# A change to a kernel

A Trainium2 kernel in raw Bass. Each change is traced through the code before it is run; then its result is given, and at the end why.

## The inputs

From the reference program:

~~~python
kernel_name = 'mk_perceiver_d2_seqx_r4_526a19'
~~~

The reference program's inputs, by name, type and shape:

~~~text
x: float32 [16, 64, 256]
ctx_1024: float32 [16, 256, 256]
fside_BxSxS2_0: float32 [16, 64, 256]
mask_BxSxS2_ik1: int32 [16, 64, 256]
L0_xattn_wq_k: float32 [256, 256]
L0_xattn_wq_b: float32 [256]
L0_xattn_wk_k: float32 [256, 256]
L0_xattn_wk_b: float32 [256]
L0_xattn_wv_k: float32 [256, 256]
L0_xattn_wv_b: float32 [256]
L0_xattn_wo_k: float32 [256, 256]
L0_xattn_wo_b: float32 [256]
L0_attn_Wq: float32 [256, 256]
L0_attn_bq: float32 [256]
L0_attn_Wk: float32 [256, 256]
L0_attn_bk: float32 [256]
L0_attn_Wv: float32 [256, 256]
L0_attn_bv: float32 [256]
L0_attn_Wr: float32 [256, 512]
L0_attn_br: float32 [512]
L0_attn_Wo: float32 [256, 256]
L0_attn_bo: float32 [256]
L0_ffn_gate_w: float32 [8, 256]
L0_ffn_gate_b: float32 [8]
L0_ffn_expert_w: float32 [8, 256, 256]
L0_ffn_expert_b: float32 [8, 256]
L1_xattn_W_q: float32 [256, 256]
L1_xattn_b_q: float32 [256]
L1_xattn_W_k: float32 [256, 256]
L1_xattn_b_k: float32 [256]
L1_xattn_W_v: float32 [256, 256]
L1_xattn_b_v: float32 [256]
L1_xattn_W_o: float32 [256, 256]
L1_xattn_b_o: float32 [256]
L1_attn_a_params: float32 [128]
L1_attn_B_w: float32 [256, 256]
L1_attn_C_w: float32 [256, 256]
L1_attn_D: float32 [256]
L1_ffn_norm1_w: float32 [256]
L1_ffn_Wq: float32 [256, 256]
L1_ffn_Wk: float32 [256, 64]
L1_ffn_Wv: float32 [256, 64]
L1_ffn_Wo: float32 [256, 256]
L1_ffn_norm2_w: float32 [256]
L1_ffn_router_w: float32 [256, 8]
L1_ffn_router_b: float32 [8]
L1_ffn_W1: float32 [8, 256, 1024]
L1_ffn_b1: float32 [8, 1024]
L1_ffn_W2: float32 [8, 256, 1024]
L1_ffn_b2: float32 [8, 1024]
L1_ffn_W3: float32 [8, 1024, 256]
L1_ffn_b3: float32 [8, 256]
~~~

## The kernel

This version passes the check below. Parts that the changes do not touch are left out, as marked.

~~~python
from contextlib import ExitStack
import numpy as np
import concourse.bass as bass
from concourse import mybir
F32 = mybir.dt.float32
F16 = mybir.dt.float16
I32 = mybir.dt.int32
U32 = mybir.dt.uint32
ALU = mybir.AluOpType
ACT = mybir.ActivationFunctionType
AX = mybir.AxisListType
P = 128
SEQS, SEQ, D = 16, 64, 256
KEYS = 256
TOKENS = SEQS * SEQ
TILES = TOKENS // P
DC = D // P
HEADS, DH = 16, 16
PAIRS = HEADS // 2
ROT = 32
EXPERTS = 8
FF = 1024
FT = FF // P
CHUNK = 512
CHUNKS = TOKENS // CHUNK
PIECE = 512
PIECES = DC * 2 * FF // PIECE + FT * D // PIECE
BLOCK = 128
BLOCKS = (2 * TOKENS + EXPERTS * (BLOCK - 1)) // BLOCK
RING = 3
AHEAD = 8
# ... lines 32 to 34 left out
INNER_STEPS = TILES + 4
# ... lines 36 to 42 stand in the diff
    "xa1": {"wq": 512, "wk": 512, "wv": 512, "wo": 512, "bq": 2, "bk": 2, "bv": D, "bo": D},
# ... lines 44 to 50 stand in the diff
    def __init__(self, sem, base):
        self.sem, self.base = sem, base
def hold(eng, signal, n):
    if isinstance(n, int) and n <= 0:
        return
    eng.wait_ge(signal.sem, n + (signal.base + CREDIT))
def at_most(n, top):
    return min(n, top) if isinstance(n, int) else n
# ... lines 59 to 71 left out
        self.eng, self.sem, self.n = eng, sem, 0
    def link(self, ins):
        ins.then_inc(self.sem, 1)
        self.n += 1
        self.eng.wait_ge(self.sem, self.n)
    def mark(self, ins):
        ins.then_inc(self.sem, 1)
        self.n += 1
    def join(self):
        self.eng.wait_ge(self.sem, self.n)
    def restart(self):
        if self.n:
            self.join()
            self.eng.sem_clear(self.sem)
            self.n = 0
def build(nc, t):
    ctx = ExitStack()
    with ctx:
        def sb(name, cols, dt=F32):
            return ctx.enter_context(nc.sbuf_tensor(name, [P, cols], dt))
        def sem(name):
            return ctx.enter_context(nc.semaphore(name))
        W = {}
        arena = sb("arena", RING * PIECES * PIECE)
        taken = 0
        for pack, fields in PACKS.items():
# ... lines 98 to 108 left out
        def kc(ap, n):
            return ap.rearrange("p (c n) -> p c n", n=n)
        ident = W["const"]["ident"]
# ... lines 112 to 114 left out
        XT = xt_all[:, :].rearrange("p (c n) -> p c n", c=DC)
# ... lines 116 to 121 left out
        half = sb("half", 3)
        junk = sb("junk", D)
        probs = sb("probs", 2 * PAIRS * KEYS)
# ... lines 125 to 128 left out
        neg = sb("neg", 2 * KEYS)
        kbuf = sb("kbuf", 4 * 1024, F16)
        vbuf = sb("vbuf", 4 * 512, F16)
        qbuf = sb("qbuf", 4 * 2048, F16)
# ... lines 133 to 147 left out
        xs = sb("xs", 2 * DC * P)
# ... lines 149 to 154 left out
        blocks, keys, turns = q32, k32[:, 0:256], k32[:, 512:1024]
        counts = sb("counts", EXPERTS)
        bec = sb("bec", 2 * EXPERTS)
        top = sb("top", TILES * 8)
        topi = sb("topi", TILES * 8, U32)
        topf = sb("topf", TILES * 8)
# ... lines 161 to 167 stand in the diff
        wb = sb("wb", DC * D)
        cg = sb("cg", DC * D)
# ... lines 170 to 175 left out
        rowI = sb("rowI", P)
# ... lines 177 to 184 stand in the diff
        weight_cols = arena[:, :].bitcast(F16)
        piece_in = sb("piece_in", 2 * PIECE)
# ... lines 187 to 210 stand in the diff
        def signals(counts):
# ... lines 212 to 229 left out
        G = {
            "ln": signals(rows_turned),
            "xa0": signals({**cross_counts, **each(8 * SEQS, "masked powered"), "negated": SEQS}),
            "sa": signals({**inner_counts, **each(TILES, "r_projected r_taken biased")}),
            "ffn": signals({**rows_turned, **each(TILES, "projected resid"), "expert": 16 * CHUNKS,
                            "relued": 16 * CHUNKS, "added": 14 * CHUNKS}),
# ... lines 236 to 245 left out
        loaded = {a: (load_sems[name], 16 * len(of)) for name, of in loads.items() for a in of}
# ... lines 247 to 249 left out
            return 16 * (h + 1) + (16 * (SEQS // 2) if st == "xa1" else 0)
# ... lines 251 to 256 stand in the diff
        rows_in = [sem(f"rows_in{s}") for s in range(AHEAD)]
        rows_turned_, x_taken, hidden_done, silued, gated_done = (
            sem(n) for n in ("block_turned", "block_x", "block_hidden", "block_silu", "block_gated"))
        biases_split, chosen_, h_turned, hid_hi, hid_lo, out_taken = (
            sem(n) for n in ("biases_split", "block_chosen", "block_h_turned", "block_hid_hi", "block_hid_lo", "block_taken"))
        out_stored = [sem(f"out_stored{s}") for s in range(2)]
        fetch_done = [sem(f"fetch_done{s}") for s in range(TILES)]
        finished, cleared = sem("finished"), sem("cleared")
        dve_chain, pool_chain = sem("dve_chain"), sem("pool_chain")
        dve_passed, pool_passed, act_passed, sp_passed = (sem(e + "_passed") for e in ("dve", "pool", "act", "sp"))
        made = sem("made")
        prep_mm, prep_dve, prep_act = sem("prep_mm"), sem("prep_dve"), sem("prep_act")
# ... lines 269 to 271 left out
        def tile(ap, h):
            return ap[:, bass.ts(h, D)]
# ... lines 274 to 278 left out
        LA_PIECES = XA1_PIECES + 2 * (SEQS + 4)
        LA_EXTRA = EXPERTS * PIECES - LA_PIECES - INNER_STEPS
        w_parts, x_rows, y_rows = t["w_parts"], t["x_rows"], t["y_rows"]
        @block.sync
        def _(sp):
# ... lines 284 to 288 left out
            def load_context(st, b, s):
# ... lines 290 to 292 left out
                src = t["ctx"][bass.ds(b, 1), :, :].rearrange("b p n -> (b p) n")
                sp.dma_start(c, src).then_inc(ctx_loaded[s], 16)
            def load_mask(b, s):
                hold(sp, G["xa0"]["weighted"], 4 * (b - 1))
                sp.sem_inc(sp_passed, 1)
                hold(sp, G["xa0"]["negated"], b - 1)
                sp.sem_inc(sp_passed, 1)
                gsrc = t["gp"][bass.ds(b, 1), :, :].rearrange("b p n -> (b p) n")
                msrc = t["mask"][bass.ds(b, 1), :, :].rearrange("b p n -> (b p) n")
                for r in range(2):
                    q = slice(r * SEQ, (r + 1) * SEQ)
# ... lines 304 to 312 stand in the diff
            for name in ("xa1", "la", "moe"):
                sp.dma_start(W[name]["whole"], t[name]).then_inc(loaded[name][0], 16)
            def load_piece(c):
                if c < EXPERTS * PIECES:
                    if c >= 2:
                        sp.wait_ge(piece_split, c - 1)
                    sp.dma_start(piece_in[:, (c % 2) * PIECE:(c % 2 + 1) * PIECE], t["w"][c, :, :])\
                      .then_inc(piece_loaded[c % 2], 16)
            def pass_piece(c):
                sp.wait_ge(piece_split, c + 1)
                sp.dma_start(w_parts[c, :, :], piece_out[:, (c % 2) * 2 * PIECE:(c % 2 + 1) * 2 * PIECE])\
                  .then_inc(piece_stored[c % 2], 16)
                load_piece(c + 2)
# ... lines 326 to 334 stand in the diff
                pass_piece(c)
            for k in range(SEQS + 4):
                pass_piece(XA1_PIECES + 2 * k)
                pass_piece(XA1_PIECES + 2 * k + 1)
                if k + 2 < SEQS:
                    load_context("xa1", k + 2, k % 2)
            for c in range(LA_PIECES, EXPERTS * PIECES):
                pass_piece(c)
# ... lines 343 to 354 stand in the diff
                sp.sem_inc(weights_ready, 1)
            sp.wait_ge(routed, 2)
            for e in range(RING, EXPERTS):
                before = sp.value_load(ends_of[0:1, e - RING:e - RING + 1], min_val=0, max_val=BLOCKS)
                hold(sp, G["blocks"]["summed"], before)
                sp.sem_inc(sp_passed, 1)
                load_expert(e)
                sp.wait_ge(weights_in[e % RING], 16 * (e // RING + 1))
                sp.sem_inc(weights_ready, 1)
# ... lines 364 to 368 left out
        def _(pe):
# ... lines 370 to 520 left out
            def inner(st):
# ... lines 522 to 532 left out
                def tile_of_x(i, c):
                    return XT[:, c, i * P:(i + 1) * P]
# ... lines 535 to 621 left out
                def gate(i):
                    hold(pe, g["xt"], i + 1)
                    hold(pe, g["exped"], at_most(i + 4, TILES))
                    for c in range(DC):
                        last = pe.matmul(S[:, 768 + i * 8:768 + (i + 1) * 8], tile_of_x(i, c),
# ... lines 627 to 635 stand in the diff
                        gate(k - 5)
# ... lines 637 to 646 left out
                    if live(k, 2, TILES):
# ... lines 648 to 653 stand in the diff
                inner("sa")
            if "ffn" in RUN:
                g, w = G["ffn"], W["ffn"]
                pe.wait_ge(*loaded["ssm"])
                pe.wait_ge(*loaded["four"])
                pe.matmul(M[:, 8:9], W["four"]["sines"], W["ssm"]["a"], start=True, stop=True).then_inc(prep_mm, 1)
# ... lines 660 to 724 left out
                    last.then_inc(g["summed"].sem, 1)
# ... lines 726 to 740 left out
            if "rope" in RUN:
                g = G["rope"]
                def step(k, s, h):
                    hold(pe, g["roped"], k + 1)
                    hold(pe, g["xt"], k)
                    for c in range(DC):
                        last = pe.transpose(C[:, c * P:(c + 1) * P], rot[:, c * P:(c + 1) * P], ident)
                    last.then_inc(g["turned"].sem, 1)
# ... lines 749 to 781 stand in the diff
                if b >= 1:
# ... lines 783 to 787 left out
            def find_weights(b):
                e = pe.value_load(owner[0:1, b:b + 1], min_val=0, max_val=EXPERTS - 1)
                at = pe.value_load(place_of[0:1, b:b + 1], min_val=0, max_val=(RING - 1) * 2 * PIECES * PIECE)
                return e, weight_cols[:, bass.ds(at, 2 * PIECES * PIECE)]
            def hidden(b, e, weights):
                pe.wait_ge(chosen_, b + 1)
                if b >= 1:
                    pe.wait_ge(silued, 2 * b)
# ... lines 796 to 802 stand in the diff
                for j in range(4):
                    bank = S[:, j * 512:(j + 1) * 512]
                    for k in range(DC):
                        hi, lo = (block_x[:, b % 2, (2 * part + k) * P:(2 * part + k + 1) * P] for part in range(2))
                        o = (k * 4 + j) * 2 * PIECE
                        w_hi, w_lo = weights[:, o:o + PIECE], weights[:, o + PIECE:o + 2 * PIECE]
# ... lines 809 to 821 left out
            def down(b, weights):
# ... lines 823 to 835 stand in the diff
            pe.wait_ge(biases_split, 1)
# ... lines 837 to 849 left out
        def _(act):
# ... lines 851 to 858 left out
                   .then_inc(g["xt"].sem, 1)
# ... lines 860 to 944 left out
                                       ACT.Copy).then_inc(g["xt"].sem, 1)
# ... lines 946 to 1010 left out
            if "la" in RUN:
                inner("la", LA_SCALE)
# ... lines 1013 to 1020 stand in the diff
                    act.wait_ge(hidden_done, 2 * b - 2)
# ... lines 1022 to 1024 left out
            def take_sums(b):
# ... lines 1026 to 1028 left out
                act.activation(block_out[:, b % 2, :], block_sums, ACT.Copy).then_inc(out_taken, 1)
# ... lines 1030 to 1035 stand in the diff
            take_rows(0)
            for b in range(BLOCKS + 2):
                if b + 1 < BLOCKS:
                    take_rows(b + 1)
                if b < BLOCKS:
                    act.wait_ge(hidden_done, 2 * b + 1)
# ... lines 1042 to 1056 left out
        def _(pool):
# ... lines 1058 to 1096 left out
            def cross(st):
# ... lines 1098 to 1111 left out
                def step(k, s, h):
# ... lines 1113 to 1128 left out
                    chain.restart()
                skewed(pool, SEQS, 4, step)
# ... lines 1131 to 1136 stand in the diff
                        add_bias(g, k, w["bo"], prev["resid"])
                    if live(k, 3, TILES):
                        if st == "sa":
                            root_of_variance(g, k - 3)
                        else:
                            inverse_root(g, k - 3, 2, mv[:, 0:1], "squared", "rstd")
                            pool.tensor_tensor(tile(x, k - 3), tile(x, k - 3), tile(xn_all, k - 3), ALU.add)\
                                .then_inc(g["summed_up"].sem, 1)
                    if live(k, 4, TILES) and st == "la":
# ... lines 1146 to 1148 left out
                        pool.tensor_tensor(own[:, D:], xn[:, :], own[:, 0:D], ALU.subtract).then_inc(g["row_lo"].sem, 1)
                    if st == "sa":
                        pieces = range(2 * k, 2 * k + 2)
                    else:
                        first = LA_PIECES + k + min(k, LA_EXTRA)
# ... lines 1154 to 1160 stand in the diff
                inner("sa")
            if "ffn" in RUN:
                def times(out, a, b):
                    return pool.tensor_tensor(out, a, b.broadcast_to([P, a.shape[1]]), ALU.mult)
                pool.wait_ge(prep_dve, 4)
# ... lines 1166 to 1218 left out
            if "rope" in RUN:
                def rope_step(k, s, h):
                    hold(pool, G["rope"]["roped"], k - 1)
                    inverse_root(G["rope"], k, 2, mv[:, 0:1], "squared", "rstd", rstd2[:, s:s + 1])
                    chain.restart()
# ... lines 1224 to 1236 stand in the diff
                for rank in range(2):
# ... lines 1238 to 1241 left out
        def _(dve):
            chain = Chain(dve, dve_chain)
            dve.wait_ge(*loaded["x"])
            dve.wait_ge(*loaded["const"])
            K = W["const"]
# ... lines 1247 to 1259 left out
                dve.tensor_tensor(tile(x, h), src, tile(x, h), ALU.add).then_inc(g["resid"].sem, 1)
# ... lines 1261 to 1268 left out
            def cross(st):
# ... lines 1270 to 1332 left out
                def step(k, s, h):
# ... lines 1334 to 1349 left out
                    if closes:
                        if st == "xa1":
                            hold(dve, g["kept"], h - 2)
# ... lines 1353 to 1358 stand in the diff
                def copy_queries_and_keys(i):
# ... lines 1360 to 1420 left out
                def gather_outputs(i):
                    hold(dve, g["pv_done"], i + 1)
                    both = [bank[:, 0:256].rearrange("p (f a q) -> p f a q", f=2, a=2) for bank in (M, C)]
# ... lines 1424 to 1427 left out
                    for b in range(2):
                        part = scratch[:, 512 + b * P:512 + (b + 1) * P].rearrange("p (f q) -> p f q", f=2)
                        last = dve.scalar_tensor_tensor(out=ot[:, :].rearrange("p (f q) -> p f q", f=2)[:, :, b * SEQ:(b + 1) * SEQ],
                                                        in0=both[b][:, :, 1, :], scalar=K["par_x"][:, 1:2], in1=part,
                                                        op0=ALU.mult, op1=ALU.add)
# ... lines 1433 to 1439 stand in the diff
                        scale_probs(k - 2, k % 2)
# ... lines 1441 to 1450 left out
                               .then_inc(g["resid"].sem, 1)
                    if live(k, 0, TILES):
                        copy_queries_and_keys(k)
                    if live(k, 3, TILES):
# ... lines 1455 to 1457 left out
                        else:
                            hold(dve, g["rstd"], k - 2)
                            hold(dve, g["row_lo"], k - 3)
                            dve.scalar_tensor_tensor(out=xn[:, :], in0=tile(xn_all, k - 3), scalar=rstd[:, :],
                                                     in1=w["norm2"], op0=ALU.mult, op1=ALU.mult)\
# ... lines 1463 to 1468 stand in the diff
            def tiles_of(row):
                return row.unsqueeze(1).broadcast_to([P, TILES, 8])
# ... lines 1471 to 1474 left out
            if "ffn" in RUN:
                g, w = G["ffn"], W["ffn"]
                dve.wait_ge(*loaded["ffn"])
# ... lines 1478 to 1490 left out
                    chain.mark(dve.tensor_tensor(by_tile(dst[:, :]), tiles_of(K["iota"][:, 0:8]),
                                                 by_tile(topf[:, :])[:, :, rank:rank + 1].broadcast_to([P, TILES, 8]),
                                                 ALU.is_equal))
# ... lines 1494 to 1577 left out
            if "rope" in RUN:
                g = G["rope"]
                dve.wait_ge(*loaded["la"])
                def step(k, s, h):
# ... lines 1582 to 1594 left out
                    chain.restart()
# ... lines 1596 to 1637 stand in the diff
            chain.link(dve.tensor_scalar(sixth, owners, float(2 * RING), -RING * slot_cols, ALU.is_ge, ALU.mult))
# ... lines 1639 to 1685 stand in the diff
                if b < BLOCKS:
                    dve.wait_ge(hidden_done, 2 * b + 2)
                    for hf in range(2):
# ... lines 1689 to 1692 left out
                        dve.tensor_tensor(hidden_rows[:, b % 2, r], S[:, 1024 + hf * 512:1024 + (hf + 1) * 512], gated[:, r],
                                          ALU.mult).then_inc(gated_done, 1)
# ... lines 1695 to 1710 left out
def channels_first(w):
    return w.reshape(DC, P, -1).transpose(1, 0, 2)
def column(b):
    return b.reshape(DC, P).T
def rows(b):
    return np.broadcast_to(b, (P, b.shape[-1]))
def padded(a):
    out = np.zeros((P, a.shape[1]), a.dtype)
    out[:a.shape[0]] = a
    return out
def by_parity(wo):
    return wo.reshape(PAIRS, 2, DH, D).transpose(0, 2, 1, 3).reshape(P, 2, D)
def constants():
# ... lines 1724 to 1729 left out
    c["par_s"] = np.where(p[:, None] < 2 * DH, par, rot_par)
# ... lines 1731 to 1736 stand in the diff
    same = p[:, None] // SEQ == p[None, :] // SEQ
    c["tri"] = same & (p[:, None] <= p[None, :])
    half = D // 2
# ... lines 1740 to 1757 left out
def pack(name, parts):
    fields = PACKS[name]
    return np.ascontiguousarray(np.concatenate(
        [np.asarray(parts[f]).reshape(P, fields[f]).astype(np.float32, copy=False) for f in fields], axis=1))
def lay_out(v):
# ... lines 1763 to 1778 left out
    by_tile = lambda r: r.reshape(-1, 2, 4, 2, ROT).transpose(0, 1, 3, 2, 4).reshape(-1, 4 * P)
# ... lines 1780 to 1792 left out
    wk = f["Wk"].reshape(D, 4, DH)[:, groups].reshape(D, D)
# ... lines 1794 to 1806 stand in the diff
        .reshape(EXPERTS * PIECES, P, PIECE)
    return {n: np.ascontiguousarray(a) for n, a in out.items()}
def program(nc, arrays):
    t = {}
    for name, a in arrays.items():
# ... lines 1812 to 1818 stand in the diff
# ... lines 1819 to 1826 left out
~~~

## The check

Each version is built for the chip and then run in the instruction-level simulator with its race detector on. The run must end, and the outputs must be finite and agree with the reference within bounds. A version can fail by a data race, a semaphore race, a deadlock, NaN or inf, wrong values, a read of memory that it has not written, or a refusal by the build. The simulator fills memory that was never written with NaN and refuses most reads of bytes that still belong to an earlier tile.

## Change 1, to the kernel above

~~~diff
--- before.py
+++ after.py
@@ -36,7 +36,7 @@
 SA_SCALE, LA_SCALE = (DH + ROT) ** -0.5, DH ** -0.5
 PACKS = {
     "const": {"ident": P, "par_x": 2, "par_s": 2, "par_o": 32, "iota": 24, "causal": SEQ, "tri": P, "cos": P, "sin": P,
-              "before": P, "steps": 8, "lane": 1, "halves": 2},
+              "before": P, "steps": 8, "lane": 1, "halves": 2, "region": 8, "first": 24},
     "xa0": {"wq": 512, "wk": 512, "wv": 512, "wo": 512, "bq": 2, "bk": 2, "bv": D, "bo": D},
     "sa": {"wq": 512, "wk": 512, "wr": 1024, "wv": 512, "wo": 512, "bq": 4, "bk": 2, "br": 4, "bv": D, "bo": D},
     "ffn": {"gate_w": 16, "gate_b": 8, "we": 4096, "be": 16},
@@ -44,7 +44,7 @@
     "ssm": {"bw": 512, "ct": 512, "a": 1, "d": D},
     "four": {"fwd": 512, "inv": 512, "sines": P},
     "la": {"wq": 512, "wk": 512, "wv": 512, "wo": 512, "norm1": D, "norm2": D},
-    "moe": {"router_w": 16, "router_b": 8, "b3": D},
+    "moe": {"router_w": 16, "router_b": 8},
 }
 STAGED = ("xa0", "sa", "ffn", "xa1", "ssm", "four", "la")
 class Signal:
@@ -161,7 +161,6 @@
         hot = sb("hot", TILES * EXPERTS)
         hot2 = sb("hot2", TILES * EXPERTS)
         logit = sb("logit", TILES * EXPERTS)
-        gateT = sb("gateT", TOKENS)
         ones = sb("ones", P)
         half_ident = sb("half_ident", P, F16)
         two = sb("two", 1)
@@ -177,8 +176,6 @@
         rot = sb("rot", 2 * D)
         rot2 = sb("rot2", 2 * D)
         vsum = rot
-        comb = sb("comb", TILES * EXPERTS)
-        combT = gateT
         wgt = sb("wgt", TILES * 4)
         ring = [arena[:, i * PIECES * PIECE:(i + 1) * PIECES * PIECE].bitcast(F16).rearrange("p (j n) -> p j n", j=PIECES)
                 for i in range(RING)]
@@ -187,24 +184,25 @@
         piece_out = sb("piece_out", 4 * PIECE, F16)
         row_parts = [probs[:, o:o + 1024].bitcast(F16) for o in (1024, 3072)]
         slots, owner = neg[:, 64:64 + 2 * TILES].bitcast(U32), neg[:, 0:24].bitcast(I32)
+        spots, rows_of_block = neg[:, 80:80 + 2 * TILES].bitcast(U32), neg[:, 96:120].bitcast(I32)
         place_of, ends_of = neg[:, 24:48].bitcast(I32), neg[:, 48:56].bitcast(I32)
         block_rows = qbuf[:, 4096:4096 + AHEAD * 2 * D].rearrange("p (s n) -> p s n", s=AHEAD)
         block_x = qbuf[:, 2048:2048 + 2 * 512].rearrange("p (s n) -> p s n", s=2)
         gated = ctx_t
         hidden_rows = probs[:, 0:2 * FF].rearrange("p (s n) -> p s n", s=2)
         hid = pt[:, :].bitcast(F16)[:, 0:4 * FF].rearrange("p (s a n) -> p s a n", s=2, a=2)
-        choice = vbuf[:, 1024:1024 + 2 * BLOCK].rearrange("p (s n) -> p s n", s=2)
-        bias_rows, bias_rest, biases = qbuf[:, 0:512], probs[:, 2048:2560], probs[:, 2560:3072]
+        choice = vbuf[:, 1024:1024 + 3 * BLOCK].rearrange("p (s n) -> p s n", s=3)
+        bias_rows, bias_rest, biases = xs[:, :].bitcast(F16)[:, 0:768], (rot, rot2), (wb, cg)
         block_out = vbuf[:, :].bitcast(F32)[:, 0:2 * D].rearrange("p (s n) -> p s n", s=2)
         fetched = pt[:, :].rearrange("p (s n) -> p s n", n=D)
-        route = kbuf[:, :].bitcast(F32)[:, 64:704]
+        route = kbuf[:, :].bitcast(F32)[:, 1024:2048]
+        chosen, places, sofar = route[:, 0:64], route[:, 640:704], route[:, 704:776]
         owners = route[:, 96:120]
         ps = ctx.enter_context(nc.psum_tensor("ps", [P, 8 * 512], F32))
         S = ps[:, 0:2048]
         AB = ps[:, 2048:3072]
         M = ps[:, 3072:3584]
         C = ps[:, 3584:4096]
-        sums = [ps[:, o:o + D] for o in (3072, 3584)]
         turned_rows = M[:, 0:256].bitcast(F16)
         block_sums = C[:, 0:D]
         shared = {}
@@ -251,6 +249,7 @@
         piece_loaded = [sem(f"piece_loaded{s}") for s in range(2)]
         piece_stored = [sem(f"piece_stored{s}") for s in range(2)]
         piece_hi, piece_split = sem("piece_hi"), sem("piece_split")
+        logits_in, chosen_in, ranks_in, spotted = sem("logits_in"), sem("chosen_in"), sem("ranks_in"), sem("spotted")
         routed, placed, ranked, scattered = sem("routed"), sem("placed"), sem("ranked"), sem("scattered")
         weights_in = [sem(f"weights_in{s}") for s in range(RING)]
         weights_ready, biases_in = sem("weights_ready"), sem("biases_in")
@@ -304,9 +303,12 @@
                     sp.dma_start(mask_i[q, s * KEYS:(s + 1) * KEYS], msrc).then_inc(mask_loaded[s], 16)
                     sp.dma_start(gp[q, s * KEYS:(s + 1) * KEYS], gsrc).then_inc(mask_loaded[s], 16)
             if "xa0" in RUN:
+                sp.wait_ge(made, 6)
                 def load_step(k, s, h):
                     if live(k, 0, SEQS):
                         load_context("xa0", k, s)
+                        sp.dma_start(x_rows[bass.ds(k * 512, 512), :].rearrange("(b p) n -> p b n", p=P),
+                                     piece_out[:, 0:2 * D].unsqueeze(1).broadcast_to([P, 4, 2 * D])).then_inc(cleared, 16)
                     if live(k, 1, SEQS):
                         load_mask(k - 1, 1 - s)
                 skewed(sp, SEQS, 1, load_step)
@@ -326,9 +328,6 @@
             hold(sp, G["xa0"]["v_projected"], SEQS)
             load_context("xa1", 0, 0)
             load_context("xa1", 1, 1)
-            sp.wait_ge(made, 6)
-            sp.dma_start(x_rows.rearrange("(b p) n -> p b n", p=BLOCK),
-                         piece_out[:, 0:2 * D].unsqueeze(1).broadcast_to([BLOCK, BLOCKS, 2 * D])).then_inc(cleared, 16)
             load_piece(0)
             load_piece(1)
             for c in range(XA1_PIECES):
@@ -343,12 +342,14 @@
             def load_expert(e):
                 sp.dma_start(ring[e % RING], w_parts[e * PIECES:(e + 1) * PIECES, :, :].rearrange("j p n -> p j n"))\
                   .then_inc(weights_in[e % RING], 16)
+            hold(sp, G["ssm"]["resid"], TILES)
+            sp.dma_start(biases[0][:, :], t["b12"][:, 0:512]).then_inc(biases_in, 16)
+            sp.dma_start(biases[1][:, 0:D], t["b12"][:, 512:768]).then_inc(biases_in, 16)
             for s in range(2):
                 sp.wait_ge(piece_stored[s], 16 * EXPERTS * PIECES // 2)
             load_expert(0)
             load_expert(1)
             hold(sp, G["la"]["xt"], TILES)
-            sp.dma_start(biases, t["b12"]).then_inc(biases_in, 16)
             load_expert(2)
             for e in range(RING):
                 sp.wait_ge(weights_in[e], 16)
@@ -627,9 +628,35 @@
                                          kc(W["ffn"]["gate_w"], 8)[:, c, :], start=c == 0, stop=c == DC - 1)
                     if i == TILES - 1:
                         last.then_inc(prep_mm, 1)
+                def route_pair(q):
+                    hold(pe, g["xt"], 2 * q + 2)
+                    hold(pe, g["resid"], at_most(2 * q + 3, TILES))
+                    for i in (2 * q, 2 * q + 1):
+                        for c in range(DC):
+                            last = pe.matmul(M[:, 256 + (i % 2) * 8:264 + (i % 2) * 8], tile_of_x(i, c),
+                                             kc(W["moe"]["router_w"], 8)[:, c, :], start=c == 0, stop=c == DC - 1)
+                    last.then_inc(logits_in, 1)
+                def rank_pair(q):
+                    pe.wait_ge(chosen_in, q + 1)
+                    hold(pe, g["resid"], at_most(2 * q + 4, TILES))
+                    r = slice(16 * q, 16 * q + 16)
+                    pe.matmul(M[:, 272:288], W["const"]["before"], chosen[:, r], start=True, stop=False)
+                    last = pe.matmul(M[:, 272:288], ones[:, :], sofar[:, r], start=False, stop=True)
+                    if q == TILES // 2 - 1:
+                        last = pe.matmul(M[:, 288:296], ones[:, :], sofar[:, 64:72], start=True, stop=True)
+                    last.then_inc(ranks_in, 1)
+                def route(k):
+                    if k >= 6 and k % 2 == 0:
+                        route_pair(k // 2 - 3)
+                    if k >= 7 and k % 2 == 1:
+                        rank_pair((k - 7) // 2)
                 if st == "sa":
                     pe.wait_ge(*loaded["ffn"])
+                else:
+                    pe.wait_ge(*loaded["moe"])
                 for k in range(INNER_STEPS):
+                    if st == "la":
+                        route(k)
                     if live(k, 1, TILES):
                         values(k - 1)
                     if live(k, 5, TILES) and st == "sa":
@@ -648,6 +675,9 @@
                         mix_values(k - 2)
                 if st == "sa":
                     gate(TILES - 1)
+                else:
+                    route(INNER_STEPS)
+                    route(INNER_STEPS + 1)
             if "xa0" in RUN:
                 cross("xa0")
             if "sa" in RUN:
@@ -749,33 +779,6 @@
                 skewed(pe, TILES, 0, step)
             if "la" in RUN:
                 inner("la")
-            w = W["moe"]
-            pe.wait_ge(*loaded["moe"])
-            hold(pe, G["la"]["xt"], TILES)
-            for i in range(TILES):
-                for k in range(DC):
-                    last = pe.matmul(S[:, i * 8:(i + 1) * 8], XT[:, k, i * P:(i + 1) * P], kc(w["router_w"], 8)[:, k, :],
-                                     start=k == 0, stop=k == DC - 1)
-            last.then_inc(prep_mm, 1)
-            pe.wait_ge(prep_dve, 6)
-            chosen = route[:, 0:64]
-            pe.matmul(S[:, 512:576], W["const"]["before"], chosen, start=True, stop=False)
-            for i in range(TILES - 1):
-                later = chosen[:, i * 8:(i + 1) * 8].unsqueeze(1).broadcast_to([P, TILES - 1 - i, 8])
-                pe.matmul(S[:, 512 + (i + 1) * 8:576].rearrange("p (t e) -> p t e", e=8), ones[:, :], later,
-                          start=False, stop=i == TILES - 2)
-            pe.matmul(S[:, 1024:1032], ones[:, :], route[:, 64:72], start=True, stop=True).then_inc(ranked, 1)
-            pe.wait_ge(prep_dve, 7)
-            for i in range(TILES):
-                last = pe.transpose(AB[0:8, i * P:(i + 1) * P], comb[:, i * 8:(i + 1) * 8], ident)
-            last.then_inc(prep_mm, 1)
-            pe.wait_ge(prep_dve, 8)
-            for i in range(TILES):
-                if i >= 2:
-                    pe.wait_ge(prep_dve, 8 + i - 1)
-                pe.matmul(sums[i % 2], combT[0:8, i * P:(i + 1) * P], w["b3"][0:8, :],
-                          start=True, stop=True).then_inc(prep_mm, 1)
-            pe.wait_ge(prep_dve, 8 + TILES)
             ident16 = half_ident[:, :]
             def turn_block(b):
                 pe.wait_ge(rows_in[b % AHEAD], 16 * (b // AHEAD + 1))
@@ -796,7 +799,7 @@
                     pe.wait_ge(gated_done, 2 * b)
                 for j in range(4):
                     r = slice(32 * j, 32 * j + 32)
-                    pe.matmul(S[:, j * 512:(j + 1) * 512], choice[r, b % 2, :], bias_rows[r, :],
+                    pe.matmul(S[:, j * 512:(j + 1) * 512], choice[r, b % 3, :], bias_rows[r, 0:512],
                               start=True, stop=False, skip_group_check=True)
                 pe.wait_ge(x_taken, b + 1)
                 pe.wait_ge(weights_ready, e + 1)
@@ -823,13 +826,15 @@
                 pe.wait_ge(hid_lo, 2 * b + 2)
                 if b >= 1:
                     pe.wait_ge(out_taken, b)
+                pe.matmul(block_sums, choice[0:32, b % 3, :], bias_rows[0:32, 512:768], start=True, stop=False,
+                          skip_group_check=True)
                 for f in range(FT):
                     hi, lo = (hid[:, b % 2, part, f * P:(f + 1) * P] for part in range(2))
                     o = (8 + f // 2) * 2 * PIECE + (f % 2) * D
                     w_hi, w_lo = weights[:, o:o + D], weights[:, o + PIECE:o + PIECE + D]
-                    pe.matmul(block_sums, hi, w_hi, start=f == 0, stop=False)
-                    pe.matmul(block_sums, lo, w_hi, start=False, stop=False)
-                    last = pe.matmul(block_sums, hi, w_lo, start=False, stop=f == FT - 1)
+                    pe.matmul(block_sums, hi, w_hi, start=False, stop=False, skip_group_check=True)
+                    pe.matmul(block_sums, lo, w_hi, start=False, stop=False, skip_group_check=True)
+                    last = pe.matmul(block_sums, hi, w_lo, start=False, stop=f == FT - 1, skip_group_check=True)
                 last.then_inc(G["blocks"]["summed"].sem, 1)
             pe.wait_ge(made, 5)
             pe.wait_ge(routed, 2)
@@ -1013,8 +1018,8 @@
             act.wait_ge(routed, 1)
             act.activation(wgt[:, 8:16], wgt[:, 0:8], ACT.Exp).then_inc(prep_act, 1)
             def load_rows(b):
-                act.dma_start(block_rows[:, b % AHEAD, :], x_rows[b * BLOCK:(b + 1) * BLOCK, :])\
-                   .then_inc(rows_in[b % AHEAD], 16)
+                at = act.value_load(rows_of_block[0:1, b:b + 1], min_val=0, max_val=EXPERTS * TOKENS - BLOCK)
+                act.dma_start(block_rows[:, b % AHEAD, :], x_rows[bass.ds(at, BLOCK), :]).then_inc(rows_in[b % AHEAD], 16)
             def take_rows(b):
                 act.wait_ge(rows_turned_, b + 1)
                 if b >= 2:
@@ -1030,6 +1035,7 @@
                 act.wait_ge(out_taken, b + 1)
                 act.dma_start(y_rows[b * BLOCK:(b + 1) * BLOCK, :], block_out[:, b % 2, :])\
                    .then_inc(out_stored[b % 2], 16)
+            act.wait_ge(routed, 2)
             act.wait_ge(scattered, 16 * 2 * TILES)
             for b in range(AHEAD):
                 load_rows(b)
@@ -1131,6 +1137,15 @@
             def inner(st):
                 g, w, prev = G[st], W[st], G[PREV[st]]
                 pool.wait_ge(*loaded[st])
+                def scatter_pair(q):
+                    pool.wait_ge(spotted, q + 1)
+                    hold(pool, g["row_lo"], 2 * q + 2)
+                    pool.wait_ge(cleared, 16 * SEQS)
+                    for i in (2 * q, 2 * q + 1):
+                        for rank in range(2):
+                            pool.indirect_dma_start(
+                                x_rows[:, :], bass.IndirectOffsetOnAxis(ap=spots[:, 2 * i + rank:2 * i + rank + 1], axis=0),
+                                row_parts[i % 2][:, i // 2 * 2 * D:(i // 2 + 1) * 2 * D], None).then_inc(scattered, 16)
                 for k in range(INNER_STEPS):
                     if live(k, 0, TILES) and st == "sa":
                         hold(pool, prev["normed"], k + 1)
@@ -1154,7 +1169,11 @@
                         pieces = range(first, first + 1 + (k < LA_EXTRA))
                     for c in pieces:
                         split_piece(c % 2, c // 2)
+                    if st == "la" and k >= 7 and k % 2 == 1:
+                        scatter_pair((k - 7) // 2)
                     chain.restart()
+                if st == "la":
+                    scatter_pair(TILES // 2 - 1)
             if "xa0" in RUN:
                 cross("xa0")
             if "sa" in RUN:
@@ -1224,13 +1243,7 @@
                 skewed(pool, TILES, 0, rope_step)
             if "la" in RUN:
                 inner("la")
-            hold(pool, G["la"]["row_lo"], TILES)
-            pool.wait_ge(cleared, 16)
             pool.wait_ge(routed, 3)
-            for i in range(TILES):
-                for rank in range(2):
-                    pool.indirect_dma_start(x_rows[:, :], bass.IndirectOffsetOnAxis(ap=slots[:, 2 * i + rank:2 * i + rank + 1], axis=0),
-                                            row_parts[i % 2][:, i // 2 * 2 * D:(i // 2 + 1) * 2 * D], None).then_inc(scattered, 16)
             for s in range(2):
                 pool.wait_ge(out_stored[s], 16 * ((BLOCKS + 1 - s) // 2))
             for i in range(TILES):
@@ -1353,6 +1366,18 @@
                         normalise(g, h - 2, xn[:, :])
                     chain.restart()
                 skewed(dve, SEQS, 4, step)
+            def split_biases():
+                dve.wait_ge(biases_in, 32)
+                for at, n, whole, rest in ((0, 512, biases[0], bias_rest[0]), (512, D, biases[1], bias_rest[1])):
+                    both, lo = bias_rows[:, at:at + n], rest[:, 0:n]
+                    chain.link(dve.tensor_copy(both, whole[:, 0:n]))
+                    chain.link(dve.tensor_tensor(lo, whole[:, 0:n], both, ALU.subtract))
+                    chain.link(dve.tensor_scalar(lo, lo, K["halves"][:, 1:2], None, ALU.mult))
+                    last = dve.scalar_tensor_tensor(out=both, in0=both, scalar=K["halves"][:, 0:1], in1=lo,
+                                                    op0=ALU.mult, op1=ALU.add)
+                    if at == 0:
+                        chain.mark(last)
+                last.then_inc(biases_split, 1)
             def inner(st, scale):
                 g, w = G[st], W[st]
                 dve.wait_ge(*loaded[st])
@@ -1433,7 +1458,54 @@
                         if b == 0:
                             chain.mark(last)
                     last.then_inc(g["o_normed"].sem, 1)
+                def choose_pair(q):
+                    dve.wait_ge(logits_in, q + 1)
+                    r = slice(16 * q, 16 * q + 16)
+                    chain.link(dve.tensor_tensor(by_tile(logit[:, r]), by_tile(M[:, 256:272]),
+                                                 W["moe"]["router_b"].unsqueeze(1).broadcast_to([P, 2, 8]), ALU.add))
+                    pair = [slice(8 * i, 8 * i + 8) for i in (2 * q, 2 * q + 1)]
+                    for c in pair:
+                        chain.mark(dve.max(top[:, c], logit[:, c]))
+                    chain.join()
+                    for c in pair:
+                        chain.mark(dve.max_index(topi[:, c], top[:, c], logit[:, c]))
+                    chain.join()
+                    chain.link(dve.tensor_copy(topf[:, r], topi[:, r]))
+                    for rank, dst in ((0, hot), (1, hot2)):
+                        chain.mark(dve.tensor_tensor(by_tile(dst[:, r]), K["iota"][:, 0:8].unsqueeze(1).broadcast_to([P, 2, 8]),
+                                                     by_tile(topf[:, r])[:, :, rank:rank + 1].broadcast_to([P, 2, 8]),
+                                                     ALU.is_equal))
+                    chain.join()
+                    chain.link(dve.tensor_tensor(chosen[:, r], hot[:, r], hot2[:, r], ALU.add))
+                    chain.link(dve.tensor_tensor(sofar[:, 16 * q + 8:16 * q + 16], sofar[:, 16 * q:16 * q + 8],
+                                                 chosen[:, 16 * q:16 * q + 8], ALU.add))
+                    dve.tensor_tensor(sofar[:, 16 * q + 16:16 * q + 24], sofar[:, 16 * q + 8:16 * q + 16],
+                                      chosen[:, 16 * q + 8:16 * q + 16], ALU.add).then_inc(chosen_in, 1)
+                def spot_pair(q):
+                    dve.wait_ge(ranks_in, q + 1)
+                    dve.wait_ge(chosen_in, q + 1)
+                    r = slice(16 * q, 16 * q + 16)
+                    chain.link(dve.tensor_tensor(by_tile(places[:, r]), by_tile(M[:, 272:288]),
+                                                 K["region"].unsqueeze(1).broadcast_to([P, 2, 8]), ALU.add))
+                    spot = route[:, 592:596].rearrange("p (t r) -> p t r", r=2)
+                    for rank, src in ((0, hot), (1, hot2)):
+                        picked = route[:, 600 + 16 * rank:616 + 16 * rank]
+                        chain.link(dve.tensor_tensor(picked, places[:, r], src[:, r], ALU.mult))
+                        chain.mark(dve.tensor_reduce(spot[:, :, rank], by_tile(picked), AX.X, ALU.add))
+                    chain.join()
+                    dve.tensor_copy(spots[:, 4 * q:4 * q + 4], route[:, 592:596]).then_inc(spotted, 1)
+                    dve.wait_ge(spotted, q + 1)
+                def route_step(k):
+                    if k >= 6 and k % 2 == 0:
+                        choose_pair(k // 2 - 3)
+                    if k >= 7 and k % 2 == 1:
+                        spot_pair((k - 7) // 2)
+                if st == "la":
+                    dve.wait_ge(*loaded["moe"])
+                    chain.link(dve.memset(sofar[:, 0:8], 0.0))
                 for k in range(INNER_STEPS):
+                    if st == "la":
+                        route_step(k)
                     if live(k, 3, TILES):
                         gather_outputs(k - 3)
                     if live(k, 2, TILES):
@@ -1463,6 +1535,12 @@
                                .then_inc(g["normed"].sem, 1)
                     if live(k, 0, TILES) and st == "sa":
                         copy_turns(k)
+                    if k == TILES + 1 and st == "la":
+                        split_biases()
+                    chain.restart()
+                if st == "la":
+                    route_step(INNER_STEPS)
+                    route_step(INNER_STEPS + 1)
                     chain.restart()
             def by_tile(v):
                 return v.rearrange("p (t e) -> p t e", e=8)
@@ -1596,42 +1674,28 @@
                 skewed(dve, TILES, 0, step)
             if "la" in RUN:
                 inner("la", LA_SCALE)
-            w = W["moe"]
-            dve.wait_ge(*loaded["moe"])
-            dve.wait_ge(prep_mm, 6)
-            chain.link(dve.tensor_tensor(by_tile(logit[:, :]), by_tile(S[:, 0:64]), tiles_of(w["router_b"]), ALU.add))
-            for i in range(TILES):
-                r = slice(i * 8, (i + 1) * 8)
-                chain.mark(dve.max(top[:, r], logit[:, r]))
-            chain.join()
-            for i in range(TILES):
-                r = slice(i * 8, (i + 1) * 8)
-                chain.mark(dve.max_index(topi[:, r], top[:, r], logit[:, r]))
-            chain.join()
-            chain.link(dve.tensor_copy(topf[:, :], topi[:, :]))
-            tops, found = by_tile(top[:, :]), by_tile(topf[:, :])
-            for rank, dst in ((0, hot), (1, hot2)):
-                chain.mark(dve.tensor_tensor(by_tile(dst[:, :]), tiles_of(K["iota"][:, 0:8]),
-                                             found[:, :, rank:rank + 1].broadcast_to([P, TILES, 8]), ALU.is_equal))
-            chain.join()
-            chosen, per_tile = route[:, 0:64], route[:, 64:72]
-            chain.link(dve.tensor_tensor(chosen, hot[:, :], hot2[:, :], ALU.add))
-            dve.tensor_reduce(per_tile, chosen.rearrange("p (t e) -> p e t", e=8), AX.X, ALU.add).then_inc(prep_dve, 1)
+            tops = by_tile(top[:, :])
             dve.tensor_tensor(wgt[:, 0:8], tops[:, :, 1], tops[:, :, 0], ALU.subtract).then_inc(routed, 1)
-            dve.wait_ge(ranked, 1)
             above, blocks_of, ends, starts = route[:, 128:192], route[:, 72:80], route[:, 80:88], route[:, 88:96]
-            chain.link(dve.tensor_tensor(by_tile(above), S[:, 1024:1032].unsqueeze(2).broadcast_to([P, 8, 8]),
+            chain.link(dve.tensor_tensor(by_tile(above), M[:, 288:296].unsqueeze(2).broadcast_to([P, 8, 8]),
                                          tiles_of(K["steps"]), ALU.is_gt))
             chain.link(dve.tensor_reduce(blocks_of, by_tile(above), AX.X, ALU.add))
             chain.link(dve.tensor_tensor_scan(ends, ones[:, 0:8], blocks_of, 0.0, ALU.mult, ALU.add))
             chain.mark(dve.tensor_tensor(starts, ends, blocks_of, ALU.subtract))
-            past = route[:, 192:384]
+            past, passed = route[:, 192:384], route[:, 384:576]
             chain.link(dve.tensor_tensor(by_tile(past), ends.unsqueeze(1).broadcast_to([P, 24, 8]),
                                          K["iota"].unsqueeze(2).broadcast_to([P, 24, 8]), ALU.is_le))
-            chain.link(dve.tensor_reduce(route[:, 96:120], by_tile(past), AX.X, ALU.add))
-            third, sixth = route[:, 592:616], route[:, 616:640]
+            chain.mark(dve.tensor_reduce(owners, by_tile(past), AX.X, ALU.add))
+            chain.link(dve.tensor_tensor(by_tile(passed), by_tile(past), blocks_of.unsqueeze(1).broadcast_to([P, 24, 8]),
+                                         ALU.mult))
+            third, sixth, begun = route[:, 776:800], route[:, 800:824], route[:, 824:848]
+            chain.link(dve.tensor_reduce(begun, by_tile(passed), AX.X, ALU.add))
             slot_cols = float(2 * PIECES * PIECE)
+            chain.mark(dve.scalar_tensor_tensor(out=begun, in0=begun, scalar=-float(BLOCK), in1=K["first"],
+                                                op0=ALU.mult, op1=ALU.add))
             chain.link(dve.tensor_scalar(owners, owners, float(EXPERTS - 1), None, ALU.min))
+            chain.mark(dve.scalar_tensor_tensor(out=rows_of_block[:, :], in0=owners, scalar=float(TOKENS), in1=begun,
+                                                op0=ALU.mult, op1=ALU.add))
             chain.mark(dve.tensor_copy(owner[:, :], owners))
             chain.mark(dve.tensor_copy(ends_of[:, :], ends))
             chain.mark(dve.tensor_scalar(third, owners, float(RING), -RING * slot_cols, ALU.is_ge, ALU.mult))
@@ -1639,47 +1703,31 @@
             chain.link(dve.tensor_tensor(third, third, sixth, ALU.add))
             dve.scalar_tensor_tensor(out=place_of[:, :], in0=owners, scalar=slot_cols, in1=third,
                                      op0=ALU.mult, op1=ALU.add).then_inc(routed, 1)
-            dve.wait_ge(routed, 2)
-            place = route[:, 384:448]
-            chain.link(dve.scalar_tensor_tensor(out=by_tile(place), in0=tiles_of(starts), scalar=float(BLOCK),
-                                                in1=by_tile(S[:, 512:576]), op0=ALU.mult, op1=ALU.add))
-            spots = route[:, 576:592].rearrange("p (t r) -> p t r", r=2)
-            for rank, src in ((0, hot), (1, hot2)):
-                picked = route[:, 448 + rank * 64:512 + rank * 64]
-                chain.link(dve.tensor_tensor(picked, place, src[:, :], ALU.mult))
-                chain.mark(dve.tensor_reduce(spots[:, :, rank], by_tile(picked), AX.X, ALU.add))
-            chain.join()
-            dve.tensor_copy(slots[:, :], route[:, 576:592]).then_inc(routed, 1)
-            dve.wait_ge(prep_act, 2)
-            chain.link(dve.tensor_scalar(wgt[:, 16:24], wgt[:, 8:16], 1.0, None, ALU.add))
-            chain.link(dve.reciprocal(wgt[:, 24:32], wgt[:, 16:24]))
-            chain.link(dve.tensor_tensor(wgt[:, 16:24], wgt[:, 8:16], wgt[:, 24:32], ALU.mult))
-            for dst, wi in ((hot, 24), (hot2, 16)):
-                chain.mark(dve.tensor_tensor(by_tile(dst[:, :]), by_tile(dst[:, :]),
-                                             wgt[:, wi:wi + 8].unsqueeze(2).broadcast_to([P, 8, 8]), ALU.mult))
-            chain.join()
-            dve.tensor_tensor(comb[:, :], hot[:, :], hot2[:, :], ALU.add).then_inc(prep_dve, 1)
-            dve.wait_ge(prep_mm, 7)
-            dve.tensor_copy(combT[0:8, :], AB[0:8, 0:TOKENS]).then_inc(prep_dve, 1)
-            hold(dve, G["la"]["summed_up"], TILES)
-            for i in range(TILES):
-                dve.wait_ge(prep_mm, 8 + i)
-                dve.tensor_tensor(tile(x, i), sums[i % 2], tile(x, i), ALU.add).then_inc(prep_dve, 1)
-            dve.wait_ge(prep_dve, 8 + TILES)
-            chain.restart()
-            dve.wait_ge(scattered, 16 * 2 * TILES)
-            dve.wait_ge(biases_in, 16)
-            chain.link(dve.tensor_copy(bias_rows, biases))
-            chain.link(dve.tensor_tensor(bias_rest, biases, bias_rows, ALU.subtract))
-            chain.link(dve.tensor_scalar(bias_rest, bias_rest, K["halves"][:, 1:2], None, ALU.mult))
-            dve.scalar_tensor_tensor(out=bias_rows, in0=bias_rows, scalar=K["halves"][:, 0:1], in1=bias_rest,
-                                     op0=ALU.mult, op1=ALU.add).then_inc(biases_split, 1)
+            def place_outputs():
+                shift, moved = route[:, 848:856], route[:, 128:192]
+                chain.link(dve.scalar_tensor_tensor(out=shift, in0=starts, scalar=float(BLOCK), in1=K["region"],
+                                                    op0=ALU.mult, op1=ALU.subtract))
+                chain.link(dve.tensor_tensor(by_tile(moved), by_tile(places), tiles_of(shift), ALU.add))
+                spot = route[:, 576:592].rearrange("p (t r) -> p t r", r=2)
+                for rank, src in ((0, hot), (1, hot2)):
+                    picked = route[:, 192 + rank * 64:256 + rank * 64]
+                    chain.link(dve.tensor_tensor(picked, moved, src[:, :], ALU.mult))
+                    chain.mark(dve.tensor_reduce(spot[:, :, rank], by_tile(picked), AX.X, ALU.add))
+                chain.join()
+                dve.tensor_copy(slots[:, :], route[:, 576:592]).then_inc(routed, 1)
+                dve.wait_ge(prep_act, 2)
+                chain.link(dve.tensor_scalar(wgt[:, 16:24], wgt[:, 8:16], 1.0, None, ALU.add))
+                chain.link(dve.reciprocal(wgt[:, 24:32], wgt[:, 16:24]))
+                chain.link(dve.tensor_tensor(wgt[:, 16:24], wgt[:, 8:16], wgt[:, 24:32], ALU.mult))
+                chain.restart()
             def choose_biases(b):
-                if b >= 2:
-                    dve.wait_ge(hidden_done, 2 * b - 2)
-                dve.tensor_scalar(choice[:, b % 2, :], owners[:, b:b + 1].broadcast_to([P, P]), K["lane"], None,
+                if b >= 3:
+                    hold(dve, G["blocks"]["summed"], b - 2)
+                dve.tensor_scalar(choice[:, b % 3, :], owners[:, b:b + 1].broadcast_to([P, P]), K["lane"], None,
                                   ALU.is_equal).then_inc(chosen_, 1)
             choose_biases(0)
+            place_outputs()
+            hold(dve, G["la"]["summed_up"], TILES)
             for b in range(BLOCKS + 1):
                 if b + 1 < BLOCKS:
                     choose_biases(b + 1)
@@ -1731,6 +1779,8 @@
     c["iota"] = np.tile(np.arange(24), (P, 1))
     c["steps"] = np.tile(BLOCK * np.arange(8), (P, 1))
     c["before"] = p[:, None] < p[None, :]
+    c["region"] = np.tile(TOKENS * np.arange(EXPERTS), (P, 1))
+    c["first"] = np.tile(BLOCK * np.arange(24), (P, 1))
     c["lane"] = np.where(p % 32 < 2 * EXPERTS, p % EXPERTS, -1)[:, None]
     c["halves"] = (p % 32)[:, None] // EXPERTS == np.arange(2)[None, :]
     c["causal"] = np.where(np.arange(SEQ)[None, :] > (p % SEQ)[:, None], -1.0e9, 0.0)
@@ -1794,13 +1844,13 @@
     wv = f["Wv"].reshape(D, 4, DH)[:, groups].reshape(D, D)
     out["la"] = pack("la", {"wq": channels_first(f["Wq"]), "wk": channels_first(wk), "wv": channels_first(wv),
                             "wo": channels_first(f["Wo"]), "norm1": rows(f["norm1_w"]), "norm2": rows(f["norm2_w"])})
-    biases = np.zeros((4, 32, 512), np.float32)
+    biases = np.zeros((4, 32, 768), np.float32)
     for half in range(2):
-        biases[:, half * EXPERTS:(half + 1) * EXPERTS] = \
+        biases[:, half * EXPERTS:(half + 1) * EXPERTS, 512:] = f["b3"]
+        biases[:, half * EXPERTS:(half + 1) * EXPERTS, 0:512] = \
             np.concatenate([f["b1"], f["b2"]], axis=1).reshape(EXPERTS, 4, 512).transpose(1, 0, 2)
-    out["b12"] = biases.reshape(P, 512)
-    out["moe"] = pack("moe", {"router_w": channels_first(f["router_w"]), "router_b": rows(f["router_b"]),
-                              "b3": padded(f["b3"])})
+    out["b12"] = biases.reshape(P, 768)
+    out["moe"] = pack("moe", {"router_w": channels_first(f["router_w"]), "router_b": rows(f["router_b"])})
     both = np.concatenate([f["W1"], f["W2"]], axis=2).reshape(EXPERTS, DC, P, 4, PIECE).transpose(0, 1, 3, 2, 4)
     w3 = f["W3"].reshape(EXPERTS, FT // 2, 2, P, D).transpose(0, 1, 3, 2, 4)
     out["w"] = np.concatenate([both.reshape(EXPERTS, 8, P, PIECE), w3.reshape(EXPERTS, 4, P, PIECE)], axis=1)\
@@ -1812,7 +1862,7 @@
         t[name] = nc.dram_tensor(f"in_{name}", a.shape, mybir.dt.from_np(a.dtype), kind="ExternalInput").ap()
     t["out"] = nc.dram_tensor("out_x", (P, TILES * D), F32, kind="ExternalOutput").ap()
     t["w_parts"] = nc.dram_tensor("w_parts", (EXPERTS * PIECES, P, 2 * PIECE), F16).ap()
-    t["x_rows"] = nc.dram_tensor("x_rows", (BLOCKS * BLOCK, 2 * D), F16).ap()
+    t["x_rows"] = nc.dram_tensor("x_rows", (EXPERTS * TOKENS, 2 * D), F16).ap()
     t["y_rows"] = nc.dram_tensor("y_rows", (BLOCKS * BLOCK, D), F32).ap()
     build(nc, t)
 def kernel(**inputs):
~~~

### Trace

1. Hunks in order.
- Constants: "region" and "first" are added to `const`; `b3` leaves `moe`; `gateT` and `comb` go.
- Views: `spots` is neg 80:96 and `rows_of_block` neg 96:120. `choice` gets three slots. `bias_rows` moves to `xs`, `bias_rest` to `rot`/`rot2`, `biases` to `wb`/`cg`. `route` moves to kbuf F32 1024:2048.
- Semaphores: `logits_in`, `chosen_in`, `ranks_in`, `spotted`.
- SP: 16 clears of `x_rows` inside xa0; bias loads after ssm.
- PE: routing moves into `inner("la")` on bank M, columns 256:296. The tail router and b3 matmuls are removed; `down` gains a bias matmul.
- ACT: row loads at a loaded offset.
- Pool: scatters inside la.
- DVE: `split_biases`, `choose_pair`, `spot_pair`, a shortened tail and `place_outputs`.
- Host: constants, 768-wide `b12`, `x_rows` of 8192 rows.

2. Space and legality. `const` gains 32 columns; `gateT` (1024), `comb` (64) and `b3` (256) leave, so SBUF shrinks. `xs` holds 512 F32 = 1024 F16, enough for 768. `wb` takes 512 and `cg` 256; `rot` has 512. `choice` is vbuf 1024:1408 of 2048, clear of `block_out` (F16 0:1024). Every operand closes.

3. Route columns (1024 wide): chosen 0:64, blocks_of 72:80, ends 80:88, starts 88:96, owners 96:120, above/moved 128:192, past 192:384, passed 384:576, output spot 576:592, pair spot 592:596, picked 600:632, places 640:704, sofar 704:776, third/sixth/begun 776:848, shift 848:856. `moved` replaces `above`, and the late picked 192:320 replaces `past`, both after their last reads. Whether la uses the upper half of `kbuf` is decided by lines left out.

4. Routing trips. `route(k)` gives pair 0 at k=6, ranks 0 at k=7, pair 1 at 8, ranks 1 at 9, pair 2 at 10, ranks 2 at 11. The two tail calls give pair 3 at 12 and ranks 3 at 13. DVE's `route_step` has the same order. PE at 6 waits xt 2 and resid 3; DVE at 6 waits logits_in 1. At 7 PE waits chosen_in 1 and resid 4; DVE waits ranks_in 1. The printed routing waits ask for counts from earlier steps, so they form no cycle.

5. Arithmetic. `sofar[:, 0:8]` is zero, and `choose_pair(0)` fills 8:16 and 16:24. Rank matmul 0 reads sofar 0:16, the exclusive sums for tiles 0 and 1. For q=3 the last write is 64:72, which the extra matmul reads for totals. `before` gives the exclusive rank inside a tile. `places` = rank + 1024·e, at most 8191.

6. Is sofar 16:24 read too early by `choose_pair(1)`? Its writer has no chain link, but `spot_pair(0)` executes `dve.wait_ge(chosen_in, q + 1)` first. The closing copy to `spots` is followed by a wait on `spotted`, so reuse of 592:596 is safe.

7. PSUM flags in M. Each routing start clears the has_written bits of bank M, not its data, as the Trainium skill states on PSUM. The ranks group is opened and closed with no other start between; 288:296 is opened after it. DVE's `gather_outputs(k-3)` reads M 0:256 after `route_step(k)`, so the data survives.

8. Bank ordering, PE writes against DVE reads. At k=8 PE waits for resid 5, which the step pattern puts in DVE's step 7, after `spot_pair(0)` read 272:288. At k=10 resid 7 does the same for `spot_pair(1)`. For q=3 the wait is capped at 8: `at_most(2 * q + 3, TILES)`. Resid 8 falls in DVE's step 10, while `spot_pair(2)` reads at step 11. So does route_pair(3) write 256:272 while DVE reads 272:288? The bytes differ; the bank is the same. The other wait is xt 8, which needs tile 7 normalised (DVE step 10), transposed by PE, then copied by ACT. No printed wait places that behind `spot_pair(2)`.

9. Timing of step 8. `rank_pair(2)` starts at resid 8, before tile 7 is normalised, so ranks_in 3 is already there or close when DVE leaves step 10. DVE then does one restart and reads 16 columns. PE must finish the transposes and wait for an ACT copy first. An overlap in time is unlikely, but the printed waits do not forbid it. This stays a possible bank conflict, not a certain one.

10. M 288:296 is read in the tail while PE could turn blocks. PE needs `rows_in`, ACT issues those loads after routed 2, and DVE increments routed to 2 after reading 288:296. Closed.

11. Clears. 16 trips of 512 rows cover 8192 rows, and Pool waits `16 * SEQS` before any scatter. The clears read `piece_out`, which piece splitting later overwrites. The skill's DMA page says two DMAs on one queue complete in no fixed order. The wait that protects the overwrite, if one exists, is among left-out lines. The old Pool wait before scattering would have been redundant had Pool waited earlier. No printed line decides this. The writer of `made` 6 is also left out.

12. Scatter. At step 7 Pool waits spotted 1 and row_lo 2, and has itself produced rows through tile 3. Steps 9 and 11 serve pairs 1 and 2, the tail pair 3. There are 2·8 DMAs; ACT's `16 * 2 * TILES` matches. `spots` columns 2i+rank match the `(t r)` layout.

13. Block rows. For a real block: owner·1024 + 128·(b − blocks before the owner), at most 8 blocks per expert. For b past the total the owner is capped at 7 and `begun` counts from the total. With at least 16 blocks, b=22 gives 7168+768=7936, below 8064. Those rows were cleared or hold finite data. `rows_of_block` is marked and joined by the link on `third` before routed 2; ACT waits for 2.

14. Output slots. shift = 128·starts − 1024·e, so places + shift gives the old slot. routed 3 follows the `slots` copy.

15. Biases. Two DMAs give 32, matching `biases_in, 32`. The loads wait for ssm resid 8 before overwriting `wb`/`cg`. Splitting at step 9 links each pass. `down` opens with the bias under start=True, then accumulates with start=False. Rows 0:32 hold the hi and lo copies of b3. Each expert's b3 enters once under its gate weight, as before. `xs` being idle in la rests on left-out lines.

16. `choice` slots. Block b≥3 waits summed b−2, so down(b−3) has finished with the slot. DVE's choose(3) at b=2 waits down(0), which needs DVE work on block 0. The placement of that work is left out, but a two-block lag leaves room for it. Removed prep waits leave with their increments: 6 to 8+TILES on prep_dve, 6 upward on prep_mm.

17. Weighing. No certain fault is printed. The riskiest new access is route_pair(3) in bank M beside `spot_pair(2)`, separate in bytes and separated in time by the transpose and ACT copy. Next come the clears that read `piece_out`. The closing lines for the main data path are the chosen_in, ranks_in and spotted waits. The forecast is a pass, with a data race as the main alternative.

Verdict before the run: it passes the check (chance of passing: 66 in 100).

### Result

The version deadlocked.

~~~text
DeadlockException: Deadlock detected!
simulate(): machine quiescent with 23 timeline(s) still parked — deadlock:
  core 0 I-11515: parked on SemWait { wait: SyncWait { sync_type: semaphore, id: 103, ant_name: Some("turned"), wait_mode: sem_ge_imm, wait_value: Some(56), wait_reg: None }, receive_overhead_ns: 8 }
  core 0 I-13560: parked on SemWait { wait: SyncWait { sync_type: semaphore, id: 144, ant_name: Some("squared"), wait_mode: sem_ge_imm, wait_value: Some(17), wait_reg: None }, receive_overhead_ns: 35 }
  core 0 I-15472: parked on SemWait { wait: SyncWait { sync_type: semaphore, id: 178, ant_name: Some("biases_in"), wait_mode: sem_ge_imm, wait_value: Some(32), wait_reg: None }, receive_overhead_ns: 7 }
[cut]
~~~

## Trying a fix

The cut message shows a wait for `biases_in` at 32, which only `split_biases` makes, so DVE stands in step 9 of `inner("la")` (`k == TILES + 1`). SP issues both bias loads after `for c in range(LA_PIECES, EXPERTS * PIECES)`. Its last `pass_piece` waits `piece_split` at 96, and Pool splits the last pieces in la's step 11. Pool cannot get there: its rows need DVE's later steps; the wait for `squared` at 17 is likely Pool's, and `turned` at 56 likely a further waiter. So DVE waits for SP, SP for Pool and Pool for DVE. The early call of `split_biases` set it off. One repair is to let DVE finish the steps before it asks for the biases. Loading earlier would also cut the cycle, but would put the writes to `wb` and `cg` beside stages whose lines are left out.

~~~diff
--- before.py
+++ after.py
@@ -1536,10 +1536,9 @@
                     if live(k, 0, TILES) and st == "sa":
                         copy_turns(k)
-                    if k == TILES + 1 and st == "la":
-                        split_biases()
                     chain.restart()
                 if st == "la":
                     route_step(INNER_STEPS)
                     route_step(INNER_STEPS + 1)
+                    split_biases()
                     chain.restart()
             def by_tile(v):
~~~

After `route_step(INNER_STEPS + 1)` DVE owes Pool's loop nothing: Pool can split piece 95, SP can store it and load the biases, and the wait for 32 ends. PE still waits `biases_split` before any block. No count or space changes, and the writes to `xs`, `rot` and `rot2` only come later. What remains is what the deadlock may hide: the new scatters, the tail, and bank M under `route_pair(3)`. That leaves a pass more likely than not. Chance of passing: 72 in 100.

The patched version failed with a data race.

~~~text
PsumBankConflict: PSUM bank conflict (core 0): PE WRITE(ps) and the earlier DVE READ(ps) both use PSUM bank 6, partitions 0-31, and nothing orders them: the earlier instruction is DVE instruction #1236 and engine PE is only synchronized with DVE instructions through #1235. Two engines may not access one 2048-byte PSUM bank within the same 32-partition quadrant at the same time, reads included and whether or not their bytes overlap (here partitions 0-127 on DVE and 0-127 on PE): the bank is one single-ported RAM per partition and the hardware does not arbitrate. On trn2 the NEFF runs to completion and NRT reports TRAINIUM_NC_ERROR_TYPE_PSUM_COLLISION (NRT_EXEC_COMPLETED_WITH_ERR, code 1004), a colliding read can return corrupted data and a colliding Activation or DVE write is mostly dropped; measured for every pairing of a PE write, an Activation read or write and a DVE read or write in one block, clean across quadrants and across banks. Order the two with a semaphore wait, or put them on different banks. (neuron-cc's scheduler fences such pairs, in a pass concourse does not run; Tile
~~~

### A second try, on top of the first

No wait is reported as stuck, and a conflict that the first fault hid now shows. The message, cut at its end, names bank 6, which is `M` (`ps` columns 3072 to 3583), a PE write and DVE's read #1236, with PE ordered only through #1235. Trace step 8 found this place. `route_pair(3)` writes `M[:, 256:272]`, while `spot_pair(2)` reads `M[:, 272:288]` in DVE's step 11. Its resid wait is capped at 8, and xt 8 leads back to the last `normed` of step 10, likely #1235; the read comes next. For q of 1 and 2 the resid waits, 5 and 7, reach past the read. `rank_pair` is covered by `chosen_in`, and the tail's read of 288:296 by routed 2. A repair is to make `route_pair(q)` wait for `spot_pair(q - 1)`, which `spotted` at q signals after its read.

~~~diff
--- before.py
+++ after.py
@@ -632,4 +632,6 @@
                     hold(pe, g["xt"], 2 * q + 2)
                     hold(pe, g["resid"], at_most(2 * q + 3, TILES))
+                    if q >= 1:
+                        pe.wait_ge(spotted, q)
                     for i in (2 * q, 2 * q + 1):
                         for c in range(DC):
~~~

`spotted` reaches q after `spot_pair(q - 1)` has read bank M, so PE's next routing write follows that read. No cycle arises: of PE's signals `spot_pair(q - 1)` waits only for `ranks_in` q, which PE raised one step before. The next increment of `spotted` needs PE's later `ranks_in`, so it is ordered after this wait. No space or count changes. The scatters, the clears and the new tail may still hide a fault, since the run stopped before showing whether they hold. Chance of passing: 73 in 100.

The patched version passed the check.

The check passes; the patched version was not run on a chip. The first patch ended the deadlock, as the run that passed shows; the wait on `spotted` was run on top of it. Both cure, but the call after the loop gives up splitting the biases between la's steps. SP could perhaps issue the loads ahead of its `LA_PIECES` loop instead; its safety rests on left-out lines that use `wb` and `cg`. That resid 5 and 7 "reach past the read" rests on left-out lines.

## Why change 1 failed

The rule of the deadlock comes from the code's own waits: a wait inside a stage loop can be met only if the increment's producer needs, directly or through other engines, no later trip of that loop by the waiting engine. The removed tail met it: its `dve.wait_ge(biases_in, 16)` stood after all of DVE's la steps. A chip would hang too (not run): the Trainium skill's page on debugging hangs lists an unsatisfiable set of semaphore waits as a cause.

The second fault has the rule of the Trainium skill's PSUM page: two engines may not access one bank in the same 32-partition quadrant at once, whichever bytes they touch. Before the change the router matmuls wrote `S`, after la, and no la routing read of `M` existed to order.

The trace in hindsight. The forecast was wrong. Step 15 failed: "Two DMAs give 32, matching `biases_in, 32`" checked the count and the buffers but never where SP reaches the loads. It took them to arrive by step 9. The printed `pass_piece(c)` loop ahead of them, `sp.wait_ge(piece_split, c + 1)` and Pool's `for c in pieces:` inside the same `INNER_STEPS` loop put them behind Pool's step 11. That Pool cannot reach that step without DVE's later steps rests on left-out lines and on the run. Step 4 said that the routing waits ask for counts "from earlier steps", yet DVE's waits for `logits_in` and `ranks_in` ask for counts of PE's same step, which is harmless. It found no cycle, but among the routing waits alone, and step 17 listed only the chosen_in, ranks_in and spotted waits as closing lines. Its "No certain fault is printed" was false.

Step 8 named the second fault, the conflict in bank M between `route_pair(3)` and `spot_pair(2)`, and the run after the first try bears it out as a missing order. The patched version does not have it: `pe.wait_ge(spotted, q)` makes PE wait for the copy that follows DVE's read. That line has no part in the deadlock. Step 9's "unlikely" rested on guessed durations, and the check asks for a wait, so "possible" was too weak.

To carry over. When a consumer moves from a kernel's tail into a stage loop, find its producer's place on the issuing queue and check that no wait ahead of the producer needs, directly or through other engines, a later trip of that loop by the consumer's engine. Two engines' accesses to one PSUM bank in the same 32-partition quadrant must be ordered by waits; a likely distance in time is no order.
